# A change to a kernel

A Trainium2 kernel in raw Bass. Each change is traced through the code before it is run; then its result is given, and at the end why.

## The inputs

From the reference program:

~~~python
kernel_name = 'mk_xattn_seq_d2_seqx_r8_76b195'
~~~

The reference program's inputs, by name, type and shape:

~~~text
x: float32 [4, 256, 256]
ctx_2048: float32 [4, 512, 256]
mask_BxS2_ik0: int32 [4, 512]
L0_xattn_q_w: float32 [256, 256]
L0_xattn_q_b: float32 [256]
L0_xattn_kv_w: float32 [256, 512]
L0_xattn_kv_b: float32 [512]
L0_xattn_out_w: float32 [256, 256]
L0_xattn_out_b: float32 [256]
L0_xattn_postnorm_w: float32 [256]
L0_xattn_mlp_w1: float32 [256, 1024]
L0_xattn_mlp_b1: float32 [1024]
L0_xattn_mlp_w2: float32 [1024, 256]
L0_xattn_mlp_b2: float32 [256]
L1_xattn_ln1_w: float32 [256]
L1_xattn_ln1_b: float32 [256]
L1_xattn_ln2_w: float32 [256]
L1_xattn_ln2_b: float32 [256]
L1_xattn_maa_x: float32 [256]
L1_xattn_maa_w1: float32 [256, 160]
L1_xattn_maa_w2: float32 [5, 32, 256]
L1_xattn_maa_stack: float32 [1, 5, 256]
L1_xattn_time_decay: float32 [256]
L1_xattn_td_w1: float32 [256, 64]
L1_xattn_td_w2: float32 [64, 256]
L1_xattn_u: float32 [32, 8, 1]
L1_xattn_Wr: float32 [256, 256]
L1_xattn_Wk: float32 [256, 256]
L1_xattn_Wv: float32 [256, 256]
L1_xattn_Wg: float32 [256, 256]
L1_xattn_Wo: float32 [256, 256]
L1_xattn_gn_w: float32 [256]
L1_xattn_gn_b: float32 [256]
L1_xattn_ffn_maa_k: float32 [256]
L1_xattn_ffn_maa_r: float32 [256]
L1_xattn_Wfk: float32 [256, 256]
L1_xattn_Wfr: float32 [256, 256]
L1_xattn_Wfv: float32 [256, 256]
~~~

## The kernel

This version passes the check below. Parts that the changes do not touch are left out, as marked.

~~~python
from contextlib import ExitStack
import numpy as np
import concourse.bass as bass
from concourse import mybir
P = 128
F32 = mybir.dt.float32
BF16 = mybir.dt.bfloat16
I32 = mybir.dt.int32
ALU = mybir.AluOpType
ACT = mybir.ActivationFunctionType
AX = mybir.AxisListType
B, TQ, TC, E = 4, 256, 512, 256
NK = TC + TQ
NH, DH = 16, 16
C = E // P
NT = NK // P
QT = TQ // P
FF = 4 * E
FC = FF // P
H, S = 32, E // 32
DM, DD = 32, 64
NF = 5
HH = NH // 2
KPART = (0, 0, 1, 1, 0, 2)
QPART = (0, 1, 0, 1, 2, 0)
NB = len(KPART)
R_MASK, R_HI, R_LO = NB * DH, NB * DH + 1, NB * DH + 2
MASKED = -1.0e30
LEAD = 5
PAIRS = NH // 2
ST_BANKS = 3
UNITS_P = 6
VW = DH + 1
COLS = {}
# ... lines 35 to 40 left out
NCOLS = _at
ROWS = {n: i for i, n in enumerate(("out_b", "b2", "gn_w", "gn_b"))}
SQUARE = ("Wr", "Wk", "Wv", "Wg", "Wo", "Wfk", "Wfr", "Wfv")
MIX = {"k": 0, "w": 1, "v": 2, "r": 3, "g": 4}
TAIL = (("oT", "A"), ("proj", "D"), ("sq", "-"), ("rms", "-"), ("z", "-"), ("zT", "A"),
        ("up0", "D"), ("up1", "D"), ("up2", "D"), ("up3", "D"), ("gelu", "-"), ("down", "D"),
        ("stat1", "-"), ("root1", "-"), ("z2", "-"), ("xaT", "A"), ("sx", "-"), ("xin", "-"), ("maa1", "A"),
        ("mix_v", "D"), ("add_v", "-"), ("mix_k", "D"), ("add_k", "-"), ("v", "A"), ("mix_w", "D"), ("add_w", "-"),
        ("k", "A"), ("mix_r", "D"), ("add_r", "-"), ("td1", "A"), ("r", "A"), ("mix_g", "D"), ("add_g", "-"),
        ("td2", "A"), ("decay", "-"), ("ruk", "-"), ("g", "D"), ("kv0", "-"), ("diag", "D"), ("gate", "-"),
        ("scan00", "-"), ("kv1", "-"), ("scan01", "-"), ("dT", "A"), ("rs0", "-"),
        ("scan10", "-"), ("scan11", "-"), ("rs1", "-"),
        ("wkv", "A"), ("ojT", "D"), ("center", "-"), ("gsq", "-"), ("gvar", "-"), ("groot", "-"), ("gout", "-"),
        ("ogT", "A"), ("wo", "D"), ("stat2", "-"), ("root2", "-"), ("z3", "-"), ("xcT", "A"), ("sx2", "-"),
        ("xk", "-"), ("kk", "A"), ("kk2", "-"), ("xr", "-"), ("rr", "A"), ("fv", "D"), ("out", "-"))
KQ = ("kq00", "kq01", "kq10", "kq11")
VP = ("vp0", "vp1", "vp2")
READS_LAST = {n: who for n, who in TAIL if who != "-"}
READS_LAST.update({n: "D" for n in KQ + ("oq", "vb")}, **{n: "A" for n in VP + ("m",)})
def kq_steps(b):
    for n in KQ:
        yield ("unit", n, b)
        if n[3] == "1":
            yield ("split", int(n[2]), b)
    yield ("spill", b)
def schedule():
    for b in (0, 1):
        yield from kq_steps(b)
        for hf in ((0, 1) if b == 0 else (2,)):
            yield ("stack", hf)
        for n in VP:
            yield ("unit", n, b)
    yield ("unit", "vb", 0)
    pairs = B * PAIRS
    def maxima(tp):
        for i in range(4):
            yield [("max", 2 * tp + i // 2, i % 2)]
            if i == 3 and tp % 4 == 3:
                yield [("unit", "m", tp // 4)]
    for tp in range(LEAD):
        for piece in maxima(tp):
            yield from piece
    for b in range(B):
        attention = []
        for tp in range(b * PAIRS, (b + 1) * PAIRS):
            ms = list(maxima(tp + LEAD)) if tp + LEAD < pairs else [[], [], [], []]
            first = [("stack", tp // 4 + 2)] if tp % 4 == 0 and 1 <= tp // 4 < 2 * B - 2 else []
            for s in range(3):
                attention.append(first + ms[s])
                first = []
                attention.append([("exp", tp, s)])
                if s or tp:
                    attention.append([("pv",) + ((tp, s - 1) if s else (tp - 1, 2))])
                if s == 0 and tp and tp % 4 == 0:
                    attention[-1].append(("unit", "oq", tp // 4 - 1))
            attention.append([x for piece in ms[3:] for x in piece])
        other = []
        if b == 0:
            k2, k3 = list(kq_steps(2)), list(kq_steps(3))
            other = [[x] for x in k2] + [[]] * 6 + [[x] for x in k3]
        else:
            tail = [[("unit" if who != "-" else "post", n, b - 1)] for n, who in TAIL]
            if b + 1 < B:
                tail[2:2] = [[("unit", n, b + 1)] for n in VP]
            other = tail
        lead = 0 if b == 0 else 4
        for i, piece in enumerate(attention):
            yield from piece
            if i >= lead:
                lo, hi = ((i - lead + k) * len(other) // (len(attention) - lead) for k in (0, 1))
                for x in other[lo:hi]:
                    yield from x
    yield ("pv", pairs - 1, 2)
    yield ("unit", "oq", 2 * B - 1)
    for n, who in TAIL:
        yield ("unit" if who != "-" else "post", n, B - 1)
STEPS = list(schedule())
UNIT = {s[1:]: i for i, s in enumerate([s for s in STEPS if s[0] == "unit"])}
ORDER = sorted(UNIT, key=UNIT.get)
def last_read(i):
    who = READS_LAST[ORDER[i][0]]
    return who, sum(READS_LAST[n] == who for n, _ in ORDER[:i + 1])
def build(nc, hT, x, mask, cols, rows, ident_in, bsum_in, bfull_in, pick_in, w_kq, w_vo, w_up, w_down, w_maa1, w_maa2, w_td1, w_td2,
          w_sq, out):
    ctx = ExitStack()
    with ctx:
        def sb(name, shape, dt=F32):
            return ctx.enter_context(nc.sbuf_tensor(name, shape, dt))
        def sem(name):
            return ctx.enter_context(nc.semaphore(name))
        COL = sb("COL", [P, NCOLS])
        ROW = sb("ROW", [P, len(ROWS), E])
        ident = sb("ident", [P, P])
        identb = sb("identb", [P, P], BF16)
# ... lines 135 to 144 left out
        Wtd1 = sb("Wtd1", [P, C, DD])
        Wtd2 = sb("Wtd2", [DD, E])
        Wsq = sb("Wsq", [P, len(SQUARE), C, E])
# ... lines 148 to 151 left out
        A = sb("A", [P, 2 * S * TQ + S * (TQ + 1)])
        kq = [A[:, c * (NK + TQ):(c + 1) * (NK + TQ)] for c in range(C)]
        at = C * (NK + TQ)
        parts = A[:, at:at + 3 * (NK + TQ)].bitcast(BF16).rearrange("p (k c n) -> p k c n", k=3, c=C)
        Kst = [sb(f"Kst{i}", [P, HH, NK], BF16) for i in range(3)]
        Qst = [sb(f"Qst{i}", [P, HH, TQ], BF16) for i in range(3)]
        Vn = [sb(f"Vn{i}", [P, NT * NH * VW + 32 - VW]) for i in range(2)]
        probs = [sb(f"probs{i}", [P, 2, TQ]) for i in range(UNITS_P)]
        mx = [sb(f"mx{i}", [P, QT, HH]) for i in range(2)]
        mhl = sb("mhl", [P, QT, 2, HH], BF16)
# ... lines 162 to 165 left out
        xob = sb("xob", [P, QT, E])
        xb2 = sb("xb2", [P, QT, E])
        Z = sb("Z", [P, QT, E])
        T = sb("T", [P, C, TQ])
        XA = sb("XA", [P, C, 1 + TQ])
        SX = sb("SX", [P, C, TQ])
        KT = sb("KT", [P, C, TQ])
        RT = sb("RT", [P, C, TQ])
        WD = sb("WD", [P, C, TQ])
        VT = sb("VT", [P, C, TQ])
        G2 = sb("G2", [P, QT, E])
        TH = sb("TH", [P, QT, E])
        VN = XA[:, :, 0:TQ]
        RUK = T[:, :, :]
        KV = [A[:, c * S * TQ:(c + 1) * S * TQ].rearrange("p (j t) -> p j t", j=S)
              for c in range(C)]
        ST8 = A[:, C * S * TQ:]
        states = ST8.rearrange("p (j t) -> p j t", j=S)
        U = KV[0]
# ... lines 185 to 192 left out
        def mixbuf(n):
            return ST8[:, n * C * TQ:(n + 1) * C * TQ].rearrange("p (c t) -> p c t", c=C)
        MIXBUF = {"v": 0, "k": 1, "w": 2, "r": 3, "g": 0}
        pMX = ctx.enter_context(nc.psum_tensor("pMX", [P, 1024], F32))
        pST = [ctx.enter_context(nc.psum_tensor(f"pST{i}", [P, 2, TQ], F32)) for i in range(ST_BANKS)]
        pO = ctx.enter_context(nc.psum_tensor("pO", [P, 512], F32))
        pW = [ctx.enter_context(nc.psum_tensor(f"pW{i}", [P, 512], F32)) for i in range(2)]
        skd = nc.dram_tensor("k_stack", (B, NB, DH, NH, NK), BF16, kind="Internal").ap()
        sqd = nc.dram_tensor("q_stack", (B, NB, DH, NH, TQ), BF16, kind="Internal").ap()
        svd = nc.dram_tensor("v_rows", (B, E, TQ), F32, kind="Internal").ap()
        unit_ready = sem("unit_ready")
        taken_by = {"A": sem("taken_by_act"), "D": sem("taken_by_dve")}
        hT_in = [sem(f"hT_in{i}") for i in range(2)]
        w_in = {n: sem(f"in_{n}") for n in ("kq", "vo", "const", "mask", "mlp", "maa", "sq")}
        const_ok = sem("const_ok")
        identb_ok = sem("identb_ok")
# ... lines 209 to 211 left out
        kq_hi = sem("kq_hi")
        kq_rem = sem("kq_rem")
        kq_mid = sem("kq_mid")
        kq_lo = sem("kq_lo")
        kq_out = sem("kq_out")
        stack_in = [sem(f"stack_in{i}") for i in range(3)]
        max_ready, max_done = sem("max_ready"), sem("max_done")
        m_split = sem("m_split")
        m_hi = sem("m_hi")
# ... lines 221 to 227 left out
        v_out, v_in = sem("v_out"), [sem(f"v_in{c}") for c in range(C)]
        out_done = sem("out_done")
        names = ("xob xb sq rr1 rs1 z gelu st1 mv1 rr2 rs2 z2 c0 sx xin mix_v mix_k mix_w mix_r mix_g wd rk ruk th wg "
                 "bg kv0 kv1 sc00 sc01 sc10 sc11 p0 p1 gs gc gq gv ge gr gw gg st2 mv2 rr3 rs3 z3 c1 sx2 xk xr kk fa "
                 "fo").split()
        did = {n: sem(f"did_{n}") for n in names}
        def col(name, i=0, n=1, p=P):
            return COL[0:p, COLS[name][0] + i:COLS[name][0] + i + n]
        def row(name, n=QT):
            return ROW[:, ROWS[name], :][:, None, :].to_broadcast([P, n, E])
        def tiles(ap):
            return ap.rearrange("p (a n) -> p a n", a=2)
        def taken(eng, name, b):
            who, n = last_read(UNIT[name, b])
            eng.wait_ge(taken_by[who], n)
        def ready(eng, name, b):
            eng.wait_ge(unit_ready, UNIT[name, b] + 1)
            return pW[UNIT[name, b] % 2]
        blk = ctx.enter_context(nc.Block())
        @blk.sync
        def _(sp):
# ... lines 249 to 261 left out
            for step in STEPS:
                kind = step[0]
                if kind == "spill":
                    b = step[1]
                    sp.wait_ge(kq_lo, C * (b + 1))
                    for k in range(NB):
                        sp.dma_start(skd[b, k].rearrange("d (h c) n -> (d h) c n", c=C),
                                     parts[:, KPART[k], :, 0:NK]).then_inc(kq_out, 16)
                        sp.dma_start(sqd[b, k].rearrange("d (h c) n -> (d h) c n", c=C),
                                     parts[:, QPART[k], :, NK:NK + TQ]).then_inc(kq_out, 16)
                elif kind == "stack":
# ... lines 273 to 275 left out
                    sp.wait_ge(kq_out, 2 * NB * 16 * (b + 1))
# ... lines 277 to 302 left out
                elif kind == "unit" and step[1] == "v":
# ... lines 304 to 307 left out
                    if b == 0:
                        sp.wait_ge(kq_out, 2 * NB * 16 * B)
# ... lines 310 to 319 left out
            sp.wait_ge(kq_out, 2 * NB * 16 * B)
            sp.wait_ge(v_out, 16 * B)
        @blk.tensor
        def _(pe):
            mm = nc.tensor.matmul
            def claim(name, b):
                i = UNIT[name, b]
                if i >= 2:
                    who, n = last_read(i - 2)
                    pe.wait_ge(taken_by[who], n)
                return pW[i % 2]
            def square(name, b, w, rhs_t, token_major):
                bk = claim(name, b)
                for m in range(2):
                    for c in range(C):
                        if token_major:
                            lhs, rhs = rhs_t[:, c, m * P:(m + 1) * P], w[:, c, :]
                        else:
                            lhs, rhs = w[:, c, m * P:(m + 1) * P], rhs_t[:, c, :]
                        last = mm(bk[:, m * 256:(m + 1) * 256], lhs, rhs, start=c == 0, stop=c == C - 1)
                last.then_inc(unit_ready, 1)
            def transposes(name, b, src):
                bk = claim(name, b)
                for c in range(C):
                    for a in range(QT):
                        last = nc.tensor.transpose(bk[:, c * TQ + a * P:c * TQ + (a + 1) * P],
                                                   src[:, a, c * P:(c + 1) * P], ident[:])
                last.then_inc(unit_ready, 1)
            pe.wait_ge(w_in["kq"], 16)
            for step in STEPS:
                kind = step[0]
                if kind == "max":
                    _, t, qt = step
                    n = t * QT + qt
                    hf, h = divmod(t, HH)
                    s = hf % 3
                    if h == 0 and qt == 0:
                        pe.wait_ge(stack_in[s], 48 * (hf // 3 + 1))
                    if n >= 1:
                        pe.wait_ge(max_done, n)
                    lhs = Qst[s][0:R_MASK + 1, h, qt * P:(qt + 1) * P]
                    mm(pMX[:, 0:512], lhs, Kst[s][0:R_MASK + 1, h, 0:512], start=True, stop=True)
                    mm(pMX[:, 512:NK], lhs, Kst[s][0:R_MASK + 1, h, 512:NK], start=True, stop=True)\
                        .then_inc(max_ready, 1)
# ... lines 364 to 397 left out
                elif kind == "unit":
# ... lines 399 to 431 left out
                    elif name == "vb":
                        pe.wait_ge(w_in["vo"], 16)
                        pe.wait_ge(w_in["const"], 96)
                        bk = claim(name, b)
# ... lines 436 to 503 left out
                    elif name in ("v", "k", "r", "g"):
                        if b == 0 and name == "v":
                            pe.wait_ge(w_in["sq"], 16)
                        pe.wait_ge(did["mix_" + name], b + 1)
                        square(name, b, Wsq[:, SQUARE.index("W" + name)], mixbuf(MIXBUF[name]), name == "g")
                    elif name == "td1":
                        pe.wait_ge(did["mix_w"], b + 1)
                        bk = claim(name, b)
                        for c in range(C):
                            last = mm(bk[0:DD, 0:TQ], Wtd1[:, c, :], mixbuf(MIXBUF["w"])[:, c, :],
# ... lines 514 to 536 left out
                    elif name == "wkv":
                        pe.wait_ge(did["p0"], b + 1)
                        pe.wait_ge(did["p1"], b + 1)
                        bk = claim(name, b)
                        for jj in range(S // 4):
                            for c in range(C):
# ... lines 543 to 573 left out
        def _(act):
            act_fn = nc.scalar.activation
            act.dma_start(COL[:], cols).then_inc(w_in["const"], 16)
            for dst, src in ((ident, ident_in), (bsum, bsum_in), (bfull, bfull_in), (pick, pick_in)):
                act.dma_start(dst[:], src).then_inc(w_in["const"], 16)
            act.dma_start(ROW[:, :, :].rearrange("p r n -> p (r n)"), rows.to_broadcast([P, len(ROWS) * E]))\
                .then_inc(w_in["const"], 16)
            act.wait_ge(w_in["const"], 96)
            for step in STEPS:
# ... lines 583 to 599 left out
                if kind == "split":
# ... lines 601 to 603 left out
                    if b >= 1:
                        act.wait_ge(kq_out, 2 * NB * 16 * b)
                    act_fn(parts[:, 0, c, :], kq[c], ACT.Copy).then_inc(kq_hi, 1)
                    act.wait_ge(kq_rem, n + 1)
                    act_fn(parts[:, 1, c, :], kq[c], ACT.Copy).then_inc(kq_mid, 1)
# ... lines 609 to 612 left out
                if name == "sq":
# ... lines 614 to 630 left out
                    act_fn(TH[:], tiles(bk[:]), ACT.Tanh, scale=0.5).then_inc(did["th"], 1)
# ... lines 632 to 677 left out
        def _(pool):
# ... lines 679 to 691 left out
            def root(src, scale, eps, first, second, b):
                g.tensor_scalar(rstd[:], src, scale, eps, ALU.mult, ALU.add).then_inc(did[first], 1)
                pool.wait_ge(did[first], b + 1)
                g.tensor_tensor(rstd[:], rstd[:], half[:], ALU.pow).then_inc(did[second], 1)
            for step in STEPS:
# ... lines 697 to 705 left out
                if name == "oq" and b % 2 == 1:
                    b = b // 2
                    if b == 0:
# ... lines 709 to 722 left out
                elif name in ("xaT", "xcT"):
# ... lines 724 to 726 left out
                    pool.wait_ge(did["z2" if first else "z3"], b + 1)
                    g.tensor_copy(XA[:, :, 0], prev).then_inc(did["c0" if first else "c1"], 1)
                elif name in ("sx", "sx2"):
                    first = name == "sx"
                    taken(pool, "xaT" if first else "xcT", b)
                    pool.wait_ge(did["c0" if first else "c1"], b + 1)
                    g.tensor_tensor(SX[:], XA[:, :, 0:TQ], XA[:, :, 1:1 + TQ], ALU.subtract).then_inc(did[name], 1)
                elif name[:4] == "add_":
                    taken(pool, "mix_" + name[4], b)
                    mb = mixbuf(MIXBUF[name[4]])
                    g.tensor_tensor(mb, mb, XA[:, :, 1:1 + TQ], ALU.add).then_inc(did["mix_" + name[4]], 1)
                elif name == "ruk":
                    taken(pool, "r", b)
                    g.tensor_tensor(RUK, RT[:], KT[:], ALU.mult).then_inc(did["rk"], 1)
                    pool.wait_ge(did["rk"], b + 1)
                    for c in range(C):
                        last = g.tensor_scalar(RUK[:, c, :], RUK[:, c, :], col("u", c), None, ALU.mult)
                    last.then_inc(did["ruk"], 1)
                elif name in ("kv0", "kv1"):
                    c = int(name[2])
                    pool.wait_ge(v_in[c], 16 * (b + 1))
                    taken(pool, "k", b)
                    g.tensor_tensor(KV[c], KV[c], KT[:, c, :][:, None, :].to_broadcast([P, S, TQ]), ALU.mult)\
                     .then_inc(did[name], 1)
                elif name == "gate":
                    taken(pool, "g", b)
                    g.tensor_tensor(TH[:], G2[:], row("gn_w"), ALU.mult).then_inc(did["wg"], 1)
                    pool.wait_ge(did["wg"], b + 1)
                    g.tensor_tensor(G2[:], G2[:], row("gn_b"), ALU.mult).then_inc(did["bg"], 1)
                elif name == "kk2":
                    taken(pool, "kk", b)
                    g.tensor_tensor(VT[:], WD[:], WD[:], ALU.mult).then_inc(did["kk"], 1)
        @blk.vector
        def _(dve):
            v = nc.vector
            dve.wait_ge(w_in["mask"], 16)
            v.tensor_scalar(maskrow[:, :, 0:TC], masks[:], 0, MASKED, ALU.is_equal, ALU.mult)
            v.memset(maskrow[:, :, TC:NK], 0.0).then_inc(mask_ok, 1)
            dve.wait_ge(w_in["const"], 96)
            v.tensor_copy(identb[:], ident[:]).then_inc(identb_ok, 1)
            def moments(x_, b, st, m):
                for a in range(QT):
                    last = v.bn_stats(stat[:, a, :], x_[:, a, :])
                last.then_inc(did[st], 1)
                dve.wait_ge(did[st], b + 1)
                for a in range(QT):
                    last = v.bn_aggr(mv[:, a, :], stat[:, a, :])
                last.then_inc(did[m], 1)
            def scan(c, first, b, done):
                at = COLS["state0"][0] + (b * C + c) * S
                js = range(first, first + S // 2)
                v.tensor_copy(states[:, first:first + S // 2, 0], COL[:, at + first:at + first + S // 2])
                for j in js:
                    last = v.tensor_tensor_scan(states[:, j, 1:1 + TQ], WD[:, c, :], KV[c][:, j, :],
                                                COL[:, at + j:at + j + 1], ALU.mult, ALU.add)
                last.then_inc(did[done], 1)
# ... lines 783 to 799 left out
            for step in STEPS:
                kind = step[0]
                if kind == "max":
                    _, t, qt = step
                    hf, h = divmod(t, HH)
                    dve.wait_ge(max_ready, t * QT + qt + 1)
                    v.tensor_reduce(mx[hf % 2][:, qt, h:h + 1], pMX[:, 0:NK], AX.X, ALU.max).then_inc(max_done, 1)
# ... lines 807 to 811 left out
                elif kind == "post":
# ... lines 813 to 829 left out
                    elif name == "xin":
                        dve.wait_ge(did["sx"], b + 1)
                        for c in range(C):
                            last = v.scalar_tensor_tensor(T[:, c, :], SX[:, c, :], col("maa_x", c), XA[:, c, 1:1 + TQ],
# ... lines 834 to 842 left out
                    elif name[:4] == "scan":
                        c, part = int(name[4]), int(name[5])
                        if part == 0:
                            dve.wait_ge(did["wd"], b + 1)
                            dve.wait_ge(did[f"kv{c}"], b + 1)
                            if c == 1:
                                dve.wait_ge(did["p0"], b + 1)
                        scan(c, part * S // 2, b, "sc" + name[4:])
                    elif name in ("rs0", "rs1"):
                        c = int(name[2])
                        dve.wait_ge(did[f"sc{c}1"], b + 1)
                        v.tensor_tensor(KV[c], states[:, :, 0:TQ], RT[:, c, :][:, None, :].to_broadcast([P, S, TQ]),
                                        ALU.mult).then_inc(did[f"p{c}"], 1)
# ... lines 856 to 858 left out
                        v.tensor_reduce(gsum[:], o3, AX.X, ALU.add).then_inc(did["gs"], 1)
# ... lines 860 to 867 left out
                        v.tensor_scalar(gvar[:], gvar[:], 1.0 / S, 1e-5, ALU.mult, ALU.add).then_inc(did["ge"], 1)
# ... lines 869 to 878 left out
                        v.tensor_tensor(SX[:], SX[:], TH[:], ALU.mult).then_inc(did["fa"], 1)
                        dve.wait_ge(did["fa"], b + 1)
                        v.tensor_tensor(SX[:], SX[:], G2[:], ALU.add).then_inc(did["gg"], 1)
# ... lines 882 to 884 left out
                elif kind == "unit":
                    _, name, b = step
                    if name == "m":
                        hf = b
                        dve.wait_ge(max_done, HH * QT * (hf + 1))
                        if hf >= 1:
                            ready(dve, "m", hf - 1)
                        v.tensor_scalar(mhl[:, :, 0, :], mx[hf % 2][:], -1.0, None, ALU.mult).then_inc(m_hi, 1)
                        dve.wait_ge(m_hi, hf + 1)
                        v.scalar_tensor_tensor(mhl[:, :, 1, :], mx[hf % 2][:], -1.0, mhl[:, :, 0, :],
# ... lines 895 to 910 left out
                    elif name == "vb":
                        out_b = ROW[:, ROWS["out_b"], :]
                        v.tensor_tensor(out_b, bk[:, 0:E], out_b, ALU.add).then_inc(taken_by["D"], 1)
# ... lines 914 to 927 left out
                        v.tensor_tensor(xob[:], view, xob[:], ALU.add).then_inc(taken_by["D"], 1)
# ... lines 929 to 936 left out
                        v.tensor_tensor(xb2[:], view, xb2[:], ALU.add).then_inc(taken_by["D"], 1)
                    elif name[:4] == "mix_":
                        f = MIX[name[4]]
                        if b == 0 and name == "mix_v":
                            dve.wait_ge(kq_out, 2 * NB * 16 * B)
                        for c in range(C):
                            last = v.scalar_tensor_tensor(mixbuf(MIXBUF[name[4]])[:, c, :], view[:, c, :],
# ... lines 944 to 951 left out
                        v.tensor_tensor(VT[:], view, VT[:], ALU.mult).then_inc(taken_by["D"], 1)
# ... lines 953 to 959 left out
                        v.tensor_tensor(xob[:], view, xb2[:], ALU.add).then_inc(taken_by["D"], 1)
                    elif name == "fv":
                        taken(dve, "rr", b)
                        v.scalar_tensor_tensor(G2[:], TH[:], 1.0, view, ALU.add, ALU.mult).then_inc(taken_by["D"], 1)
def kernel(**inputs):
# ... lines 965 to 970 left out
    def chunked(w):
        return w.reshape(w.shape[0] // P, P, -1).transpose(1, 0, 2).reshape(P, -1)
    def by_dim(w):
        return w.reshape(-1, NH // C, C, DH).transpose(0, 2, 3, 1).reshape(w.shape[0], E)
# ... lines 975 to 1011 left out
    args = {n: nc.dram_tensor(n, a.shape, mybir.dt.from_np(a.dtype), kind="ExternalInput").ap()
            for n, a in arrays.items()}
    out = nc.dram_tensor("out", (B, TQ, E), F32, kind="ExternalOutput").ap()
# ... lines 1015 to 1018 left out
~~~

## The check

Each version is built for the chip and then run in the instruction-level simulator with its race detector on. The run must end, and the outputs must be finite and agree with the reference within bounds. A version can fail by a data race, a semaphore race, a deadlock, NaN or inf, wrong values, a read of memory that it has not written, or a refusal by the build. The simulator fills memory that was never written with NaN and refuses most reads of bytes that still belong to an earlier tile.

## Change 1, to the kernel above

~~~diff
--- before.py
+++ after.py
@@ -21,9 +21,11 @@
 DM, DD = 32, 64
 NF = 5
 HH = NH // 2
-KPART = (0, 0, 1, 1, 0, 2)
-QPART = (0, 1, 0, 1, 2, 0)
-NB = len(KPART)
+NB = 6
+K_BLOCKS = ((0, 0, 3, 1), (1, 3, 5, 1), (2, 5, 6, 1))
+Q_BLOCKS = ((0, 0, 4, 3), (0, 5, 6, 1), (1, 1, 5, 3), (2, 2, 3, 1))
+SPILLS = C * (len(K_BLOCKS) + len(Q_BLOCKS))
+FILLS = 3
 R_MASK, R_HI, R_LO = NB * DH, NB * DH + 1, NB * DH + 2
 MASKED = -1.0e30
 LEAD = 5
@@ -45,14 +47,14 @@
 TAIL = (("oT", "A"), ("proj", "D"), ("sq", "-"), ("rms", "-"), ("z", "-"), ("zT", "A"),
         ("up0", "D"), ("up1", "D"), ("up2", "D"), ("up3", "D"), ("gelu", "-"), ("down", "D"),
         ("stat1", "-"), ("root1", "-"), ("z2", "-"), ("xaT", "A"), ("sx", "-"), ("xin", "-"), ("maa1", "A"),
-        ("mix_v", "D"), ("add_v", "-"), ("mix_k", "D"), ("add_k", "-"), ("v", "A"), ("mix_w", "D"), ("add_w", "-"),
-        ("k", "A"), ("mix_r", "D"), ("add_r", "-"), ("td1", "A"), ("r", "A"), ("mix_g", "D"), ("add_g", "-"),
-        ("td2", "A"), ("decay", "-"), ("ruk", "-"), ("g", "D"), ("kv0", "-"), ("diag", "D"), ("gate", "-"),
-        ("scan00", "-"), ("kv1", "-"), ("scan01", "-"), ("dT", "A"), ("rs0", "-"),
-        ("scan10", "-"), ("scan11", "-"), ("rs1", "-"),
+        ("mix_v", "D"), ("add_v", "-"), ("mix_w", "D"), ("v", "A"), ("add_w", "-"), ("mix_k", "D"), ("add_k", "-"),
+        ("td1", "A"), ("k", "A"), ("mix_r", "D"), ("add_r", "-"), ("td2", "A"), ("decay", "-"), ("mix_g", "D"),
+        ("add_g", "-"), ("kv1", "-"), ("r", "A"), ("kv0", "-"), ("ruk", "-"), ("scan00", "-"), ("rs00", "-"),
+        ("g", "D"), ("scan01", "-"), ("rs01", "-"),
+        ("scan10", "-"), ("rs10", "-"), ("diag", "D"), ("scan11", "-"), ("gate", "-"), ("rs11", "-"), ("dT", "A"),
         ("wkv", "A"), ("ojT", "D"), ("center", "-"), ("gsq", "-"), ("gvar", "-"), ("groot", "-"), ("gout", "-"),
         ("ogT", "A"), ("wo", "D"), ("stat2", "-"), ("root2", "-"), ("z3", "-"), ("xcT", "A"), ("sx2", "-"),
-        ("xk", "-"), ("kk", "A"), ("kk2", "-"), ("xr", "-"), ("rr", "A"), ("fv", "D"), ("out", "-"))
+        ("xk", "-"), ("kk", "A"), ("xr", "-"), ("kk2", "-"), ("rr", "A"), ("fv", "D"), ("out", "-"))
 KQ = ("kq00", "kq01", "kq10", "kq11")
 VP = ("vp0", "vp1", "vp2")
 READS_LAST = {n: who for n, who in TAIL if who != "-"}
@@ -62,54 +64,47 @@
         yield ("unit", n, b)
         if n[3] == "1":
             yield ("split", int(n[2]), b)
-    yield ("spill", b)
 def schedule():
-    for b in (0, 1):
-        yield from kq_steps(b)
-        for hf in ((0, 1) if b == 0 else (2,)):
-            yield ("stack", hf)
-        for n in VP:
-            yield ("unit", n, b)
+    pairs = B * PAIRS
+    def fill(tp, i):
+        yield ("max", tp * 2 * FILLS + i)
+        if tp % 4 == 3 and i == 2 * FILLS - 1:
+            yield ("unit", "m", tp // 4)
+    def spread(slots, others, lead=0):
+        n = len(slots) - lead
+        for i, slot in enumerate(slots):
+            yield from slot
+            if i >= lead:
+                for other in others[(i - lead) * len(others) // n:(i - lead + 1) * len(others) // n]:
+                    yield from other
+    yield from kq_steps(0)
+    for hf in (0, 1):
+        yield ("stack", hf)
+    for n in VP:
+        yield ("unit", n, 0)
     yield ("unit", "vb", 0)
-    pairs = B * PAIRS
-    def maxima(tp):
-        for i in range(4):
-            yield [("max", 2 * tp + i // 2, i % 2)]
-            if i == 3 and tp % 4 == 3:
-                yield [("unit", "m", tp // 4)]
-    for tp in range(LEAD):
-        for piece in maxima(tp):
-            yield from piece
+    first = [list(fill(tp, i)) for tp in range(LEAD) for i in range(2 * FILLS)]
+    yield from spread(first, [[x] for x in kq_steps(1)] + [[("stack", 2)]] + [[("unit", n, 1)] for n in VP])
     for b in range(B):
         attention = []
         for tp in range(b * PAIRS, (b + 1) * PAIRS):
-            ms = list(maxima(tp + LEAD)) if tp + LEAD < pairs else [[], [], [], []]
-            first = [("stack", tp // 4 + 2)] if tp % 4 == 0 and 1 <= tp // 4 < 2 * B - 2 else []
+            ahead = [list(fill(tp + LEAD, i)) if tp + LEAD < pairs else [] for i in range(2 * FILLS)]
+            if tp % 4 == 0 and 1 <= tp // 4 < 2 * B - 2:
+                attention.append([("stack", tp // 4 + 2)])
             for s in range(3):
-                attention.append(first + ms[s])
-                first = []
-                attention.append([("exp", tp, s)])
+                attention.append(ahead[2 * s] + [("exp", tp, s)])
+                attention.append(ahead[2 * s + 1])
                 if s or tp:
-                    attention.append([("pv",) + ((tp, s - 1) if s else (tp - 1, 2))])
+                    attention[-1].append(("pv",) + ((tp, s - 1) if s else (tp - 1, 2)))
                 if s == 0 and tp and tp % 4 == 0:
                     attention[-1].append(("unit", "oq", tp // 4 - 1))
-            attention.append([x for piece in ms[3:] for x in piece])
-        other = []
         if b == 0:
-            k2, k3 = list(kq_steps(2)), list(kq_steps(3))
-            other = [[x] for x in k2] + [[]] * 6 + [[x] for x in k3]
+            other = [[x] for x in kq_steps(2)] + [[]] * 6 + [[x] for x in kq_steps(3)]
         else:
-            tail = [[("unit" if who != "-" else "post", n, b - 1)] for n, who in TAIL]
+            other = [[("unit" if who != "-" else "post", n, b - 1)] for n, who in TAIL]
             if b + 1 < B:
-                tail[2:2] = [[("unit", n, b + 1)] for n in VP]
-            other = tail
-        lead = 0 if b == 0 else 4
-        for i, piece in enumerate(attention):
-            yield from piece
-            if i >= lead:
-                lo, hi = ((i - lead + k) * len(other) // (len(attention) - lead) for k in (0, 1))
-                for x in other[lo:hi]:
-                    yield from x
+                other[2:2] = [[("unit", n, b + 1)] for n in VP]
+        yield from spread(attention, other, 0 if b == 0 else 3)
     yield ("pv", pairs - 1, 2)
     yield ("unit", "oq", 2 * B - 1)
     for n, who in TAIL:
@@ -157,7 +152,7 @@
         Qst = [sb(f"Qst{i}", [P, HH, TQ], BF16) for i in range(3)]
         Vn = [sb(f"Vn{i}", [P, NT * NH * VW + 32 - VW]) for i in range(2)]
         probs = [sb(f"probs{i}", [P, 2, TQ]) for i in range(UNITS_P)]
-        mx = [sb(f"mx{i}", [P, QT, HH]) for i in range(2)]
+        mx = [sb(f"mx{i}", [P, 2, QT, HH]) for i in range(2)]
         mhl = sb("mhl", [P, QT, 2, HH], BF16)
         mT = sb("mT", [2 * HH, TQ], BF16)
         oTs = sb("oTs", [P, 4, TQ])
@@ -190,10 +185,10 @@
         gvar = sb("gvar", [P, QT * H])
         gtmp = sb("gtmp", [P, QT * H])
         grstd = sb("grstd", [P, QT * H])
-        def mixbuf(n):
-            return ST8[:, n * C * TQ:(n + 1) * C * TQ].rearrange("p (c t) -> p c t", c=C)
-        MIXBUF = {"v": 0, "k": 1, "w": 2, "r": 3, "g": 0}
-        pMX = ctx.enter_context(nc.psum_tensor("pMX", [P, 1024], F32))
+        mixed = {n: ST8[:, i * C * TQ:(i + 1) * C * TQ].rearrange("p (c t) -> p c t", c=C)
+                 for i, n in enumerate("vkwr")}
+        mixed["g"] = Z[:, :, :]
+        pMX = [ctx.enter_context(nc.psum_tensor(f"pMX{i}", [P, 512], F32)) for i in range(2)]
         pST = [ctx.enter_context(nc.psum_tensor(f"pST{i}", [P, 2, TQ], F32)) for i in range(ST_BANKS)]
         pO = ctx.enter_context(nc.psum_tensor("pO", [P, 512], F32))
         pW = [ctx.enter_context(nc.psum_tensor(f"pW{i}", [P, 512], F32)) for i in range(2)]
@@ -203,7 +198,7 @@
         unit_ready = sem("unit_ready")
         taken_by = {"A": sem("taken_by_act"), "D": sem("taken_by_dve")}
         hT_in = [sem(f"hT_in{i}") for i in range(2)]
-        w_in = {n: sem(f"in_{n}") for n in ("kq", "vo", "const", "mask", "mlp", "maa", "sq")}
+        w_in = {n: sem(f"in_{n}") for n in ("kq", "vo", "cols", "const", "mask", "mlp", "maa", "sq")}
         const_ok = sem("const_ok")
         identb_ok = sem("identb_ok")
         rows_set = sem("rows_set")
@@ -216,6 +211,7 @@
         kq_out = sem("kq_out")
         stack_in = [sem(f"stack_in{i}") for i in range(3)]
         max_ready, max_done = sem("max_ready"), sem("max_done")
+        m_all = sem("m_all")
         m_split = sem("m_split")
         m_hi = sem("m_hi")
         m_in = [sem(f"m_in{i}") for i in range(2)]
@@ -227,8 +223,8 @@
         x_in = sem("x_in")
         v_out, v_in = sem("v_out"), [sem(f"v_in{c}") for c in range(C)]
         out_done = sem("out_done")
-        names = ("xob xb sq rr1 rs1 z gelu st1 mv1 rr2 rs2 z2 c0 sx xin mix_v mix_k mix_w mix_r mix_g wd rk ruk th wg "
-                 "bg kv0 kv1 sc00 sc01 sc10 sc11 p0 p1 gs gc gq gv ge gr gw gg st2 mv2 rr3 rs3 z3 c1 sx2 xk xr kk fa "
+        names = ("xob xb sq rr1 rs1 z gelu st1 mv1 rr2 rs2 z2 c0 sx xin mix_v mix_k mix_w mix_r mix_g wd ruk th wg "
+                 "bg kv0 kv1 sc00 sc01 sc10 sc11 p00 p01 p10 p11 gs gc gq gv ge gr gw gg st2 mv2 rr3 rs3 z3 c1 sx2 xk xr kk fa "
                  "fo").split()
         did = {n: sem(f"did_{n}") for n in names}
         def col(name, i=0, n=1, p=P):
@@ -261,19 +257,22 @@
             sp.dma_start(Wsq[:], w_sq).then_inc(w_in["sq"], 16)
             for step in STEPS:
                 kind = step[0]
-                if kind == "spill":
-                    b = step[1]
-                    sp.wait_ge(kq_lo, C * (b + 1))
-                    for k in range(NB):
-                        sp.dma_start(skd[b, k].rearrange("d (h c) n -> (d h) c n", c=C),
-                                     parts[:, KPART[k], :, 0:NK]).then_inc(kq_out, 16)
-                        sp.dma_start(sqd[b, k].rearrange("d (h c) n -> (d h) c n", c=C),
-                                     parts[:, QPART[k], :, NK:NK + TQ]).then_inc(kq_out, 16)
+                if kind == "split":
+                    _, c, b = step
+                    for part, split in enumerate((kq_hi, kq_mid, kq_lo)):
+                        sp.wait_ge(split, C * b + c + 1)
+                        for blocks, dst, lo, hi in ((K_BLOCKS, skd, 0, NK), (Q_BLOCKS, sqd, NK, NK + TQ)):
+                            for p_, first, end, by in blocks:
+                                if p_ == part:
+                                    n = len(range(first, end, by))
+                                    sp.dma_start(dst[b, first:end:by, :, c::C].rearrange("k d h n -> (d h) k n"),
+                                                 parts[:, part, c, lo:hi][:, None].to_broadcast([P, n, hi - lo]))\
+                                      .then_inc(kq_out, 16)
                 elif kind == "stack":
                     hf = step[1]
                     b, part = divmod(hf, 2)
                     s = hf % 3
-                    sp.wait_ge(kq_out, 2 * NB * 16 * (b + 1))
+                    sp.wait_ge(kq_out, SPILLS * 16 * (b + 1))
                     if hf >= 3:
                         sp.wait_ge(st_ready, 24 * (hf - 2))
                     else:
@@ -306,7 +305,7 @@
                     sp.dma_start(svd[b].rearrange("(c p) t -> p c t", p=P), VT[:]).then_inc(v_out, 16)
                     sp.wait_ge(v_out, 16 * (b + 1))
                     if b == 0:
-                        sp.wait_ge(kq_out, 2 * NB * 16 * B)
+                        sp.wait_ge(kq_out, SPILLS * 16 * B)
                     taken(sp, "down", b)
                     for c in range(C):
                         src = svd[b].rearrange("(c h j) t -> c h (j t)", c=C, j=S)[c]
@@ -317,7 +316,7 @@
                     sp.wait_ge(did["fo"], b + 1)
                     sp.dma_start(out[b].rearrange("(a p) n -> p a n", p=P), Z[:]).then_inc(out_done, 16)
             sp.wait_ge(out_done, 16 * B)
-            sp.wait_ge(kq_out, 2 * NB * 16 * B)
+            sp.wait_ge(kq_out, SPILLS * 16 * B)
             sp.wait_ge(v_out, 16 * B)
         @blk.tensor
         def _(pe):
@@ -349,18 +348,19 @@
             for step in STEPS:
                 kind = step[0]
                 if kind == "max":
-                    _, t, qt = step
-                    n = t * QT + qt
+                    n = step[1]
+                    t, i = divmod(n, FILLS)
                     hf, h = divmod(t, HH)
                     s = hf % 3
-                    if h == 0 and qt == 0:
+                    if h == 0 and i == 0:
                         pe.wait_ge(stack_in[s], 48 * (hf // 3 + 1))
-                    if n >= 1:
-                        pe.wait_ge(max_done, n)
-                    lhs = Qst[s][0:R_MASK + 1, h, qt * P:(qt + 1) * P]
-                    mm(pMX[:, 0:512], lhs, Kst[s][0:R_MASK + 1, h, 0:512], start=True, stop=True)
-                    mm(pMX[:, 512:NK], lhs, Kst[s][0:R_MASK + 1, h, 512:NK], start=True, stop=True)\
-                        .then_inc(max_ready, 1)
+                    if n >= 2:
+                        pe.wait_ge(max_done, n - 1)
+                    jobs = ((i, 0, 512, 0),) if i < QT else ((0, 512, NK, 0), (1, 512, NK, NK - 512))
+                    for qt, lo, hi, at in jobs:
+                        last = mm(pMX[n % 2][:, at:at + hi - lo], Qst[s][0:R_MASK + 1, h, qt * P:(qt + 1) * P],
+                                  Kst[s][0:R_MASK + 1, h, lo:hi], start=True, stop=True)
+                    last.then_inc(max_ready, 1)
                 elif kind == "exp":
                     _, tp, stage = step
                     hf = tp // 4
@@ -431,7 +431,8 @@
                         last.then_inc(unit_ready, 1)
                     elif name == "vb":
                         pe.wait_ge(w_in["vo"], 16)
-                        pe.wait_ge(w_in["const"], 96)
+                        pe.wait_ge(w_in["cols"], 16)
+                        pe.wait_ge(w_in["const"], 80)
                         bk = claim(name, b)
                         for c in range(C):
                             last = mm(bk[:, 0:E], col("v_b", c).to_broadcast([P, P]), Wvo[:, 1, c, :],
@@ -505,12 +506,12 @@
                         if b == 0 and name == "v":
                             pe.wait_ge(w_in["sq"], 16)
                         pe.wait_ge(did["mix_" + name], b + 1)
-                        square(name, b, Wsq[:, SQUARE.index("W" + name)], mixbuf(MIXBUF[name]), name == "g")
+                        square(name, b, Wsq[:, SQUARE.index("W" + name)], mixed[name], name == "g")
                     elif name == "td1":
                         pe.wait_ge(did["mix_w"], b + 1)
                         bk = claim(name, b)
                         for c in range(C):
-                            last = mm(bk[0:DD, 0:TQ], Wtd1[:, c, :], mixbuf(MIXBUF["w"])[:, c, :],
+                            last = mm(bk[0:DD, 0:TQ], Wtd1[:, c, :], mixed["w"][:, c, :],
                                       start=c == 0, stop=c == C - 1)
                         last.then_inc(unit_ready, 1)
                     elif name == "td2":
@@ -535,10 +536,10 @@
                             last = mm(bk[:, c * TQ:(c + 1) * TQ], bfull[:], RUK[:, c, :], start=True, stop=True)
                         last.then_inc(unit_ready, 1)
                     elif name == "wkv":
-                        pe.wait_ge(did["p0"], b + 1)
-                        pe.wait_ge(did["p1"], b + 1)
                         bk = claim(name, b)
                         for jj in range(S // 4):
+                            pe.wait_ge(did[f"p0{jj}"], b + 1)
+                            pe.wait_ge(did[f"p1{jj}"], b + 1)
                             for c in range(C):
                                 for j4 in range(4):
                                     last = mm(bk[32 * j4:32 * j4 + 32, jj * TQ:(jj + 1) * TQ], bsum[:, c, :],
@@ -573,12 +574,11 @@
         @blk.scalar
         def _(act):
             act_fn = nc.scalar.activation
-            act.dma_start(COL[:], cols).then_inc(w_in["const"], 16)
+            act.dma_start(COL[:], cols).then_inc(w_in["cols"], 16)
             for dst, src in ((ident, ident_in), (bsum, bsum_in), (bfull, bfull_in), (pick, pick_in)):
                 act.dma_start(dst[:], src).then_inc(w_in["const"], 16)
             act.dma_start(ROW[:, :, :].rearrange("p r n -> p (r n)"), rows.to_broadcast([P, len(ROWS) * E]))\
                 .then_inc(w_in["const"], 16)
-            act.wait_ge(w_in["const"], 96)
             for step in STEPS:
                 kind = step[0]
                 if kind == "exp":
@@ -602,7 +602,7 @@
                     n = C * b + c
                     taken(act, f"kq{c}1", b)
                     if b >= 1:
-                        act.wait_ge(kq_out, 2 * NB * 16 * b)
+                        act.wait_ge(kq_out, SPILLS * 16 * b)
                     act_fn(parts[:, 0, c, :], kq[c], ACT.Copy).then_inc(kq_hi, 1)
                     act.wait_ge(kq_rem, n + 1)
                     act_fn(parts[:, 1, c, :], kq[c], ACT.Copy).then_inc(kq_mid, 1)
@@ -610,7 +610,9 @@
                 if kind not in ("unit", "post"):
                     continue
                 _, name, b = step
-                if name == "sq":
+                if name == "vb":
+                    act.wait_ge(w_in["cols"], 16)
+                elif name == "sq":
                     taken(act, "proj", b)
                     if b >= 1:
                         act.wait_ge(out_done, 16 * b)
@@ -705,6 +707,7 @@
                 _, name, b = step
                 if name == "oq" and b % 2 == 1:
                     b = b // 2
+                    pool.wait_ge(w_in["cols"], 16)
                     if b == 0:
                         taken(pool, "vb", 0)
                     pool.wait_ge(x_in, 16 * (b + 1))
@@ -726,24 +729,12 @@
                     prev = COL[:, at:at + 2 * C].rearrange("p (c k) -> p c k", c=C)[:, :, 1 if first else 0]
                     pool.wait_ge(did["z2" if first else "z3"], b + 1)
                     g.tensor_copy(XA[:, :, 0], prev).then_inc(did["c0" if first else "c1"], 1)
-                elif name in ("sx", "sx2"):
-                    first = name == "sx"
-                    taken(pool, "xaT" if first else "xcT", b)
-                    pool.wait_ge(did["c0" if first else "c1"], b + 1)
-                    g.tensor_tensor(SX[:], XA[:, :, 0:TQ], XA[:, :, 1:1 + TQ], ALU.subtract).then_inc(did[name], 1)
-                elif name[:4] == "add_":
+                elif name == "add_g":
                     taken(pool, "mix_" + name[4], b)
-                    mb = mixbuf(MIXBUF[name[4]])
+                    mb = mixed[name[4]]
                     g.tensor_tensor(mb, mb, XA[:, :, 1:1 + TQ], ALU.add).then_inc(did["mix_" + name[4]], 1)
-                elif name == "ruk":
-                    taken(pool, "r", b)
-                    g.tensor_tensor(RUK, RT[:], KT[:], ALU.mult).then_inc(did["rk"], 1)
-                    pool.wait_ge(did["rk"], b + 1)
-                    for c in range(C):
-                        last = g.tensor_scalar(RUK[:, c, :], RUK[:, c, :], col("u", c), None, ALU.mult)
-                    last.then_inc(did["ruk"], 1)
-                elif name in ("kv0", "kv1"):
-                    c = int(name[2])
+                elif name == "kv1":
+                    c = 1
                     pool.wait_ge(v_in[c], 16 * (b + 1))
                     taken(pool, "k", b)
                     g.tensor_tensor(KV[c], KV[c], KT[:, c, :][:, None, :].to_broadcast([P, S, TQ]), ALU.mult)\
@@ -753,17 +744,20 @@
                     g.tensor_tensor(TH[:], G2[:], row("gn_w"), ALU.mult).then_inc(did["wg"], 1)
                     pool.wait_ge(did["wg"], b + 1)
                     g.tensor_tensor(G2[:], G2[:], row("gn_b"), ALU.mult).then_inc(did["bg"], 1)
-                elif name == "kk2":
-                    taken(pool, "kk", b)
-                    g.tensor_tensor(VT[:], WD[:], WD[:], ALU.mult).then_inc(did["kk"], 1)
+                elif name in ("rs00", "rs10"):
+                    c = int(name[2])
+                    pool.wait_ge(did[f"sc{c}0"], b + 1)
+                    taken(pool, "r", b)
+                    g.tensor_tensor(KV[c][:, 0:S // 2], states[:, 0:S // 2, 0:TQ],
+                                    RT[:, c, :][:, None, :].to_broadcast([P, S // 2, TQ]), ALU.mult)\
+                     .then_inc(did[f"p{c}0"], 1)
         @blk.vector
         def _(dve):
             v = nc.vector
             dve.wait_ge(w_in["mask"], 16)
             v.tensor_scalar(maskrow[:, :, 0:TC], masks[:], 0, MASKED, ALU.is_equal, ALU.mult)
             v.memset(maskrow[:, :, TC:NK], 0.0).then_inc(mask_ok, 1)
-            dve.wait_ge(w_in["const"], 96)
-            v.tensor_copy(identb[:], ident[:]).then_inc(identb_ok, 1)
+            dve.wait_ge(w_in["cols"], 16)
             def moments(x_, b, st, m):
                 for a in range(QT):
                     last = v.bn_stats(stat[:, a, :], x_[:, a, :])
@@ -800,10 +794,15 @@
             for step in STEPS:
                 kind = step[0]
                 if kind == "max":
-                    _, t, qt = step
+                    n = step[1]
+                    t, i = divmod(n, FILLS)
                     hf, h = divmod(t, HH)
-                    dve.wait_ge(max_ready, t * QT + qt + 1)
-                    v.tensor_reduce(mx[hf % 2][:, qt, h:h + 1], pMX[:, 0:NK], AX.X, ALU.max).then_inc(max_done, 1)
+                    dve.wait_ge(max_ready, n + 1)
+                    if i < QT:
+                        src, dst = pMX[n % 2][:, 0:512], mx[hf % 2][:, 0, i, h:h + 1]
+                    else:
+                        src, dst = tiles(pMX[n % 2][:]), mx[hf % 2][:, 1, :, h]
+                    v.tensor_reduce(dst, src, AX.X, ALU.max).then_inc(max_done, 1)
                 elif kind == "split":
                     _, c, b = step
                     n = C * b + c
@@ -827,6 +826,30 @@
                             last = v.tensor_scalar(Z[:, a, :], src[:, a, :], mv[:, a, 0:1], rstd[:, a:a + 1],
                                                    ALU.subtract, ALU.mult)
                         last.then_inc(did[name], 1)
+                    elif name in ("sx", "sx2"):
+                        first = name == "sx"
+                        taken(dve, "xaT" if first else "xcT", b)
+                        dve.wait_ge(did["c0" if first else "c1"], b + 1)
+                        v.tensor_tensor(SX[:], XA[:, :, 0:TQ], XA[:, :, 1:1 + TQ], ALU.subtract).then_inc(did[name], 1)
+                    elif name in ("add_v", "add_k", "add_w", "add_r"):
+                        taken(dve, "mix_" + name[4], b)
+                        mb = mixed[name[4]]
+                        v.tensor_tensor(mb, mb, XA[:, :, 1:1 + TQ], ALU.add).then_inc(did["mix_" + name[4]], 1)
+                    elif name == "kv0":
+                        dve.wait_ge(v_in[0], 16 * (b + 1))
+                        taken(dve, "k", b)
+                        v.tensor_tensor(KV[0], KV[0], KT[:, 0, :][:, None, :].to_broadcast([P, S, TQ]), ALU.mult)\
+                         .then_inc(did[name], 1)
+                    elif name == "ruk":
+                        taken(dve, "r", b)
+                        taken(dve, "k", b)
+                        for c in range(C):
+                            last = v.scalar_tensor_tensor(RUK[:, c, :], RT[:, c, :], col("u", c), KT[:, c, :],
+                                                          ALU.mult, ALU.mult)
+                        last.then_inc(did["ruk"], 1)
+                    elif name == "kk2":
+                        taken(dve, "kk", b)
+                        v.tensor_tensor(VT[:], WD[:], WD[:], ALU.mult).then_inc(did["kk"], 1)
                     elif name == "xin":
                         dve.wait_ge(did["sx"], b + 1)
                         for c in range(C):
@@ -846,13 +869,16 @@
                             dve.wait_ge(did["wd"], b + 1)
                             dve.wait_ge(did[f"kv{c}"], b + 1)
                             if c == 1:
-                                dve.wait_ge(did["p0"], b + 1)
+                                dve.wait_ge(did["p00"], b + 1)
+                                dve.wait_ge(did["p01"], b + 1)
                         scan(c, part * S // 2, b, "sc" + name[4:])
-                    elif name in ("rs0", "rs1"):
+                    elif name in ("rs01", "rs11"):
                         c = int(name[2])
                         dve.wait_ge(did[f"sc{c}1"], b + 1)
-                        v.tensor_tensor(KV[c], states[:, :, 0:TQ], RT[:, c, :][:, None, :].to_broadcast([P, S, TQ]),
-                                        ALU.mult).then_inc(did[f"p{c}"], 1)
+                        taken(dve, "r", b)
+                        v.tensor_tensor(KV[c][:, S // 2:], states[:, S // 2:, 0:TQ],
+                                        RT[:, c, :][:, None, :].to_broadcast([P, S // 2, TQ]), ALU.mult)\
+                         .then_inc(did[f"p{c}1"], 1)
                     elif name == "center":
                         o3 = SX[:, :, :].rearrange("p a (h j) -> p (a h) j", j=S)
                         taken(dve, "ojT", b)
@@ -886,12 +912,18 @@
                     _, name, b = step
                     if name == "m":
                         hf = b
-                        dve.wait_ge(max_done, HH * QT * (hf + 1))
+                        if hf == 0:
+                            dve.wait_ge(w_in["const"], 80)
+                            v.tensor_copy(identb[:], ident[:]).then_inc(identb_ok, 1)
+                        dve.wait_ge(max_done, HH * FILLS * (hf + 1))
+                        m = mx[hf % 2]
+                        v.tensor_tensor(m[:, 0], m[:, 0], m[:, 1], ALU.max).then_inc(m_all, 1)
+                        dve.wait_ge(m_all, hf + 1)
                         if hf >= 1:
                             ready(dve, "m", hf - 1)
-                        v.tensor_scalar(mhl[:, :, 0, :], mx[hf % 2][:], -1.0, None, ALU.mult).then_inc(m_hi, 1)
+                        v.tensor_scalar(mhl[:, :, 0, :], m[:, 0], -1.0, None, ALU.mult).then_inc(m_hi, 1)
                         dve.wait_ge(m_hi, hf + 1)
-                        v.scalar_tensor_tensor(mhl[:, :, 1, :], mx[hf % 2][:], -1.0, mhl[:, :, 0, :],
+                        v.scalar_tensor_tensor(mhl[:, :, 1, :], m[:, 0], -1.0, mhl[:, :, 0, :],
                                                ALU.mult, ALU.subtract).then_inc(m_split, 1)
                     if READS_LAST[name] != "D":
                         continue
@@ -909,6 +941,7 @@
                                                    ALU.add, ALU.mult)
                         last.then_inc(taken_by["D"], 1)
                     elif name == "vb":
+                        dve.wait_ge(w_in["const"], 80)
                         out_b = ROW[:, ROWS["out_b"], :]
                         v.tensor_tensor(out_b, bk[:, 0:E], out_b, ALU.add).then_inc(taken_by["D"], 1)
                     elif name == "oq":
@@ -938,9 +971,9 @@
                     elif name[:4] == "mix_":
                         f = MIX[name[4]]
                         if b == 0 and name == "mix_v":
-                            dve.wait_ge(kq_out, 2 * NB * 16 * B)
-                        for c in range(C):
-                            last = v.scalar_tensor_tensor(mixbuf(MIXBUF[name[4]])[:, c, :], view[:, c, :],
+                            dve.wait_ge(kq_out, SPILLS * 16 * B)
+                        for c in range(C):
+                            last = v.scalar_tensor_tensor(mixed[name[4]][:, c, :], view[:, c, :],
                                                           col("stack", f * C + c), SX[:, c, :], ALU.add, ALU.mult)
                         last.then_inc(taken_by["D"], 1)
                     elif name == "g":
~~~

### Trace

1. Hunks in order.
 - Constants: KPART/QPART become K_BLOCKS/Q_BLOCKS, SPILLS, FILLS.
 - TAIL reordered; `spill` step gone; `schedule` rewritten with `fill` and `spread`.
 - `mx` gains a dimension; `mixbuf` becomes `mixed`, with "g" in Z; pMX becomes two tensors of one bank each.
 - Semaphores: `cols` split from `const`, `m_all` added, p0/p1 become p00..p11, `rk` removed.
 - SP spills per split. PE max jobs, vb waits and wkv waits change.
 - ACT loses its const wait. Pool loses sx, ruk, kv0, kk2 and most adds, and gains rs00/rs10.
 - DVE gains those operations, a late identb copy, and the m merge.

2. Do the blocks keep the six products? K_BLOCKS gives hi to 0,1,2, mid to 3,4, lo to 5. Q_BLOCKS: `range(0,4,3)` is 0,3 and 5 for hi; 1,4 mid; 2 lo. Pairs: (0,0),(0,1),(0,2),(1,0),(1,1),(2,0). The old lists give the same six pairs, permuted. All blocks 0..5 are written on both sides.

3. Is the spill view right? `dst[b, first:end:by, :, c::C]` becomes (d h) k n. The h stride is 2 rows over 8 values, 16 rows, which equals the d stride, so (d h) is one 128-long dimension. The head index is 2h+c, as before. The source is `[P, n, hi-lo]` with a zero step, and a DMA source may repeat. The last dimension is contiguous.

4. Count: each c has 3 K and 4 Q DMAs, and SPILLS = 2*7 = 14, so 224 per batch. Can a later batch's increments meet an earlier wait? Batch b's c=0 spill waits for kq_hi, which follows ACT's `wait_ge(kq_out, SPILLS * 16 * b)`. So every increment up to 224b lands before any DMA of batch b is issued. ACT's second wait (c=1) repeats a value it has already passed. `stack` 3 (value 448) repeats `stack` 2's wait on SP. `stack` 4 (672) comes after batch 3 was issued, which itself came after 672. Final 896. The counts are sound.

5. Are parts overwritten while a DMA reads them? hi is written after ACT's wait. rem, mid and lo follow kq_hi through kq_rem and kq_mid; part of DVE's split is left out. SP waits for hi, mid and lo separately, with C*b+c+1, one increment per split. This closes from the printed lines.

6. Fills. n=0: bank 0, Q tile 0, columns 0:512. n=1: bank 1, Q tile 1. n=2: waits max_done 1, writes bank 0 at 0:256 and 256:512, both from keys 512:768. n=3 waits 2 and uses bank 1. n=191 (t=63, i=2) waits 190. Reduction n-2 brings max_done to n-1, so the bank is free. The second `start=True` in one bank clears bits, not data, as the Trainium skill's PSUM page says, and neither half accumulates. PSUM: 2+3+1+2 = 8 banks.

7. Reduce shapes: i<2 is [P,512] to [P,1]; i=2 is [P,2,256] to `mx[..][:, 1, :, h]`, [P,2]. Unit m for hf=0 stands after n=23, and DVE waits 24, then merges, waits m_all, then reads. The Trainium skill's vector page says same-engine read-after-write needs a semaphore; m_all supplies it. Every mx element read was written: 8 heads by 3 fills.

8. Schedule: `stack` 3 at tp=4 precedes the first hf=3 fill at tp=7. With lead=3, at tp=8 the slots are stack, exp, pv+oq, so tail steps start after oq; at tp=24 there is no stack and oq is in slot 1. vp(b+1) follows the last pv of b-1. Fills run five pairs ahead, so m(hf) precedes exp of hf. Printed waits look at earlier steps, so no cycle shows.

9. Constants: COL has its own 16; ident, bsum, bfull, pick and ROW total 5*16 = 80. DVE waits cols before the loop and const 80 before identb and before out_b. PE waits both at vb. ACT waits cols at vb; Pool waits cols at its first oq, and its vb wait carries ROW. Does PE need identb earlier than the moved copy? Unit m falls after vb, and the copy is in DVE's own m step before mhl. DVE's lines 783 to 799 are left out.

10. S = 8, so states hold 8*257 = 2056 columns and four mixed buffers take 2048. scan00 overwrites columns 0:1028, mixed v, k and the start of w. v is covered by kv0's v_in chain, k by taken k, w by `wd` after td2, r by ruk's taken r. mix_g is no longer there: does Z hold live data? z2 was last read by the xaT transposes, and DVE passed taken xaT at sx. z3 comes after DVE consumed unit g, hence after PE read Z. `sq` waits for out_done.

11. rs00 on Pool: KV[0][:,0:4] is free after sc00, and RT after taken r. scan10 waits p00 and p01 before overwriting states; scan11 follows that wait for p01 on the same queue. rs10 reads states 0..3 after sc10; the next mix_v follows ojT, after wkv, which waits p10. wkv: S//4 = 2, so jj is 0 or 1 and names p00, p10, p01, p11 exist; half jj covers j 4jj..4jj+3, exactly S//2.

12. Moved operations: kv0 is guarded by v_in[0] and taken k, and scan00 waits did kv0. ruk waits r and k; T's reader maa1 finished before mix_v. sx waits xaT and c0. The adds wait their mix, and dT's write over XA follows PE's unit g, so Pool's add_g read is done; DVE's adds precede diag. kk2 waits kk. Pool reads no PSUM. DVE order kv0, ruk, scan00, g, scan01, rs01, scan10, diag, scan11, rs11 and Pool order kv1, rs00, rs10, gate wait only backward.

13. Weighing: no printed line leads to a fault. The riskiest new accesses are the Pool read of states in rs00 against scan10's overwrite, closed by `dve.wait_ge(did["p00"], b + 1)`, and the counted kq_out with spills per half, closed by ACT's wait before each hi. The remaining doubt is in left-out lines that might use removed names or early constants. A pass is forecast.

Verdict before the run: it passes the check (chance of passing: 82 in 100).

### Result

The version passed the check.

## Why change 1 passed

A near version failed with a data race:

~~~text
RaceCondition: Single-core race (core 0)
WRITE(A) without proper synchronization with prior op READ(A) which is PE instruction #643, but this WRITE is only synchronized with PE instructions through #633.
Prior Instruction I-1239 :  PE Matmult wait:S[taken_by_dve]>=31 out=[dt.float32@pW1_set:[[512, 128], [1, 256]]] in=[dt.float32@Wsq_set+1536:[[4096, 128], [1, 256]], dt.float32@A_set+4096:[[6152, 128], [1, 128]]] start_tensor_calc=True stop_tensor_calc=False tile_size=(128, 128) tile_position=(0, 0) 
Current Instruction I-4251 : DVE TensorCopy wait:S[did_kv0]>=1 out=[dt.float32@A_set+4096:[[6152, 128], [257, 4]]] in=[dt.float32@COL_set+58:[[124, 128], [1, 4]]] 
~~~

From that version to this one (the hunks that bear on the fault; one other is left out):

~~~diff
--- before.py
+++ after.py
@@ -186,7 +186,7 @@
         gtmp = sb("gtmp", [P, QT * H])
         grstd = sb("grstd", [P, QT * H])
-        def mixbuf(n):
-            return ST8[:, n * C * TQ:(n + 1) * C * TQ].rearrange("p (c t) -> p c t", c=C)
-        MIXBUF = {"v": 0, "k": 1, "w": 2, "r": 3, "g": 0}
+        mixed = {n: ST8[:, i * C * TQ:(i + 1) * C * TQ].rearrange("p (c t) -> p c t", c=C)
+                 for i, n in enumerate("vkwr")}
+        mixed["g"] = Z[:, :, :]
         pMX = [ctx.enter_context(nc.psum_tensor(f"pMX{i}", [P, 512], F32)) for i in range(2)]
         pST = [ctx.enter_context(nc.psum_tensor(f"pST{i}", [P, 2, TQ], F32)) for i in range(ST_BANKS)]
@@ -507,10 +507,10 @@
                             pe.wait_ge(w_in["sq"], 16)
                         pe.wait_ge(did["mix_" + name], b + 1)
-                        square(name, b, Wsq[:, SQUARE.index("W" + name)], mixbuf(MIXBUF[name]), name == "g")
+                        square(name, b, Wsq[:, SQUARE.index("W" + name)], mixed[name], name == "g")
                     elif name == "td1":
                         pe.wait_ge(did["mix_w"], b + 1)
                         bk = claim(name, b)
                         for c in range(C):
-                            last = mm(bk[0:DD, 0:TQ], Wtd1[:, c, :], mixbuf(MIXBUF["w"])[:, c, :],
+                            last = mm(bk[0:DD, 0:TQ], Wtd1[:, c, :], mixed["w"][:, c, :],
                                       start=c == 0, stop=c == C - 1)
                         last.then_inc(unit_ready, 1)
@@ -732,5 +732,5 @@
                 elif name == "add_g":
                     taken(pool, "mix_" + name[4], b)
-                    mb = mixbuf(MIXBUF[name[4]])
+                    mb = mixed[name[4]]
                     g.tensor_tensor(mb, mb, XA[:, :, 1:1 + TQ], ALU.add).then_inc(did["mix_" + name[4]], 1)
                 elif name == "kv1":
@@ -974,5 +974,5 @@
                             dve.wait_ge(kq_out, SPILLS * 16 * B)
                         for c in range(C):
-                            last = v.scalar_tensor_tensor(mixbuf(MIXBUF[name[4]])[:, c, :], view[:, c, :],
+                            last = v.scalar_tensor_tensor(mixed[name[4]][:, c, :], view[:, c, :],
                                                           col("stack", f * C + c), SX[:, c, :], ALU.add, ALU.mult)
                         last.then_inc(taken_by["D"], 1)
~~~

The riskiest place is the input buffer of unit `g`. The new TAIL puts `scan00` before `g`; the old one had `g` first, so DVE had already taken unit `g`, and PE's read was over, before the states were written.

In the near version, `MIXBUF` gives "g" slot 0 of ST8, which starts at C*S*TQ = 2*8*256 = 4096 in A. The message shows PE's Matmult reading `A_set+4096` beside `Wsq_set+1536`. Since 3*C*E = 1536, that is index 3 of SQUARE, `Wg`, so this is unit `g`. The other access is DVE's TensorCopy to `A_set+4096` with `[257, 4]`, from COL: the state seed in `scan`. Its wait `did_kv0` says nothing about unit `g`, hence "only synchronized with PE instructions through #633" against a read at #643.

`mixed["g"] = Z[:, :, :]` takes that operand out of A. The scans still cover the v, k, w and r slots, whose readers are finished by the v_in chain, `taken(dve, "k", b)`, `did["wd"]` and `taken(dve, "r", b)`. Z is free by then: the xaT transposes that read z2 were taken at `sx`, and z3 is written after DVE has consumed unit `g`. The deciding rule, that a write must be ordered after another engine's earlier read, comes from the message.

On a chip. No chip run of this version is shown, and a pass in the simulator leaves that open.

The trace in hindsight. The forecast was right. Step 10 decided it: it recounted 8*257 = 2056 state columns against 2048 mixed ones, said of the overwritten slots "mix_g is no longer there", and showed Z free. Step 13 ranked the Pool read in `rs00` and the kq_out count as riskiest and left out the move of "g", which the near run shows to be needed.

No step's conclusion is found false, but step 5 overstates its ground: "This closes from the printed lines" cannot hold while the Pool lines that write the low part are left out. The recounts agree: 14 spills and 224 per batch, fill 191 waiting for 190, 24 for the first m, 80 for const.

Steps 5 and 9 leaned partly on left-out lines (DVE's split, DVE's lines before its loop), and step 10 on unprinted readers of Z. The pass settles those doubts for the simulator only.

To carry over. When a reordering moves a write to an aliased scratch region ahead of a unit that used to precede it, list every slot the write covers, and for each find the wait that proves its last reader on another engine is done.
